# Early, approximate next state for the recurrence: a second set of accumulator columns, with new h_pre and h_rnd buffers and their semaphores on PE, ACT and DVE

A Trainium2 kernel in raw Bass, reviewed for correctness before it was run.

## The reference

~~~python
import numpy as np
import jax
import jax.numpy as jnp
def _softmax(x, axis=-1):
    return jax.nn.softmax(x, axis=axis)
def _gelu(x):
    return jax.nn.gelu(x, approximate=True)
def _silu(x):
    return jax.nn.silu(x)
def _sigmoid(x):
    return jax.nn.sigmoid(x)
def _layernorm(x, axis=-1, eps=1e-05):
    m = jnp.mean(x, axis=axis, keepdims=True)
    v = jnp.var(x, axis=axis, keepdims=True)
    return (x - m) / jnp.sqrt(v + eps)
def _scatter_add(tgt, idx, src, axis=0):
    return tgt.at[idx].add(src)
def _segment_sum(src, seg, n):
    return jax.ops.segment_sum(src, seg, n)
kernel_name = 'mk_cond_resid_d2_seqx_r4_5b225a'
def setup_inputs(seed: int=0):
    np.random.seed(seed)
    _w = jnp.asarray
    def _rec_inputs():
        import jax
        import jax.numpy as jnp
        _rk = jax.random.key(seed)
        x = -0.0002928 + 1 * jax.random.normal(jax.random.fold_in(_rk, 1), (2, 1024, 256), jnp.float32)
        _lenS = 1024 - jax.random.randint(jax.random.fold_in(_rk, 7), (2,), 0, max(1, 1024 // 4) + 1, jnp.int32)
        _lenS2 = 1024 - jax.random.randint(jax.random.fold_in(_rk, 8), (2,), 0, max(1, 1024 // 4) + 1, jnp.int32)
        cond_1024 = -0.00356592 + 0.997978 * jax.random.normal(jax.random.fold_in(_rk, 11), (2, 256), jnp.float32)
        return (x, cond_1024)
    x, cond_1024 = _rec_inputs()
    def _L0_cond_setup():
        import jax, jax.numpy as jnp
        import numpy as np
        B, T, D = (128, 32, 256)
        ADA, INTER, RANK = (256, 256, 8)
        LN_EPS = 1e-05
        def _layernorm(x, g, b):
            mu = jnp.mean(x, axis=-1, keepdims=True)
            var = jnp.var(x, axis=-1, keepdims=True)
            return (x - mu) * jax.lax.rsqrt(var + LN_EPS) * g + b
        key = jax.random.key(seed)
        ks = jax.random.split(key, 9)
        return {'x': jax.random.normal(ks[0], (B, T, D), dtype=jnp.float32), 'ada_emb': jax.random.normal(ks[1], (B, ADA), dtype=jnp.float32), 'base_layer': jax.random.normal(ks[2], (D, D), dtype=jnp.float32), 'w1': jax.random.normal(ks[3], (ADA, INTER), dtype=jnp.float32) * 0.02, 'b1': jnp.zeros((INTER,), dtype=jnp.float32), 'w2': jax.random.normal(ks[4], (INTER, 2 * D * RANK), dtype=jnp.float32) * 0.02, 'b2': jnp.zeros((2 * D * RANK,), dtype=jnp.float32), 'ln_g': jnp.ones((ADA,), dtype=jnp.float32), 'ln_b': jnp.zeros((ADA,), dtype=jnp.float32)}
    _L0_cond_all = _L0_cond_setup()
    _L0_cond_in = {k: v for k, v in _L0_cond_all.items() if k in ('base_layer', 'w1', 'b1', 'w2', 'b2', 'ln_g', 'ln_b')}
    del _L0_cond_all
    def _L1_cond_setup():
        import jax, jax.numpy as jnp
        import numpy as np
        N, T, D, H = (64, 128, 256, 256)
        key = jax.random.key(seed)
        k1, k2, k3, k4 = jax.random.split(key, 4)
        x = jax.random.normal(k1, (N, T, D), dtype=jnp.float32)
        h0 = jax.random.normal(k2, (N, H), dtype=jnp.float32)
        Wx = jax.random.normal(k3, (D, H), dtype=jnp.float32) / np.sqrt(D)
        Wh = jax.random.normal(k4, (H, H), dtype=jnp.float32) / np.sqrt(H)
        b = jnp.zeros((H,), dtype=jnp.float32)
        return {'x': x, 'h0': h0, 'Wx': Wx, 'Wh': Wh, 'b': b}
    _L1_cond_all = _L1_cond_setup()
    _L1_cond_in = {k: v for k, v in _L1_cond_all.items() if k in ('Wx', 'Wh', 'b')}
    del _L1_cond_all
    return {'x': x, 'cond_1024': cond_1024, 'L0_cond_base_layer': _L0_cond_in['base_layer'], 'L0_cond_w1': _L0_cond_in['w1'], 'L0_cond_b1': _L0_cond_in['b1'], 'L0_cond_w2': _L0_cond_in['w2'], 'L0_cond_b2': _L0_cond_in['b2'], 'L0_cond_ln_g': _L0_cond_in['ln_g'], 'L0_cond_ln_b': _L0_cond_in['ln_b'], 'L1_cond_Wx': _L1_cond_in['Wx'], 'L1_cond_Wh': _L1_cond_in['Wh'], 'L1_cond_b': _L1_cond_in['b']}
def reference(x, cond_1024, L0_cond_base_layer, L0_cond_w1, L0_cond_b1, L0_cond_w2, L0_cond_b2, L0_cond_ln_g, L0_cond_ln_b, L1_cond_Wx, L1_cond_Wh, L1_cond_b):
    import jax
    import jax.numpy as jnp
    def _L0_cond_ref(x, ada_emb, base_layer, w1, b1, w2, b2, ln_g, ln_b):
        import jax, jax.numpy as jnp
        import numpy as np
        B, T, D = (128, 32, 256)
        ADA, INTER, RANK = (256, 256, 8)
        LN_EPS = 1e-05
        def _layernorm(x, g, b):
            mu = jnp.mean(x, axis=-1, keepdims=True)
            var = jnp.var(x, axis=-1, keepdims=True)
            return (x - mu) * jax.lax.rsqrt(var + LN_EPS) * g + b
        b, t, d = x.shape
        ae = _layernorm(ada_emb, ln_g, ln_b)
        h = jax.nn.gelu(ae @ w1 + b1, approximate=False)
        xw = h @ w2 + b2
        x_a, x_b = jnp.split(xw, 2, axis=-1)
        x_a = x_a.reshape(b, d, RANK)
        x_b = x_b.reshape(b, d, RANK)
        layer = base_layer[None, :, :] + jnp.einsum('bdr,bkr->bdk', x_a, x_b)
        out = jnp.einsum('btc,bco->bto', x, layer)
        return x + out
    def _L1_cond_ref(x, h0, Wx, Wh, b):
        import jax, jax.numpy as jnp
        import numpy as np
        N, T, D, H = (64, 128, 256, 256)
        xW = jnp.einsum('ntd,dh->nth', x, Wx) + b
        xW_t = jnp.swapaxes(xW, 0, 1)
        def step(prev_h, xw):
            next_h = jnp.tanh(prev_h @ Wh + xw)
            return (next_h, next_h)
        _, h_t = jax.lax.scan(step, h0, xW_t)
        return jnp.swapaxes(h_t, 0, 1)
    x = x + _L0_cond_ref(x, cond_1024, L0_cond_base_layer, L0_cond_w1, L0_cond_b1, L0_cond_w2, L0_cond_b2, L0_cond_ln_g, L0_cond_ln_b)
    x = x + _L1_cond_ref(x, cond_1024, L1_cond_Wx, L1_cond_Wh, L1_cond_b)
    return x
_drawn_inputs = setup_inputs
def setup_inputs(seed=0):
    import zlib
    import numpy as np
    out = dict(_drawn_inputs(seed))
    spreads = {'L0_cond_b1': (0.0, 0.8),
     'L0_cond_b2': (0.0, 0.1),
     'L0_cond_ln_g': (1.0, 0.6),
     'L0_cond_ln_b': (0.0, 0.8),
     'L1_cond_b': (0.0, 0.8)}
    factors = {'L1_cond_Wh': 5.885}
    for name, (base, spread) in spreads.items():
        noise = np.random.default_rng([zlib.crc32(name.encode()), seed]).standard_normal(out[name].shape)
        drawn = base * np.exp(spread * noise) if base else spread * noise
        out[name] = jnp.asarray(drawn.astype(out[name].dtype))
    for name, factor in factors.items():
        out[name] = (out[name] * factor).astype(out[name].dtype)
    return out
~~~

## The kernel before

This version passed the check below.

~~~python
from contextlib import ExitStack
import numpy as np
import concourse.bass as bass
from concourse import mybir
F32, F16 = mybir.dt.float32, mybir.dt.float16
ACT, ALU = mybir.ActivationFunctionType, mybir.AluOpType
P = 128
NB = 2
T = 1024
D = 256
NM = D // P
RANK = 8
COLS = NM * NB
BLOCK = 32
HALF = BLOCK // 2
NBLOCK = T // BLOCK
PAIRS = HALF // 2
SCALE = 256.0
LN_EPS = 1e-5
A, B = 0, 1
def cond_recurrence(nc, x, cond, base, w1, b1, w2, b2, ln_g, ln_b, wx, wh, b, out):
    ctx = ExitStack()
    with ctx:
        def sb(name, shape, dt=F32):
            return ctx.enter_context(nc.sbuf_tensor(name, shape, dt))
        def pb(name, shape, dt=F32):
            return ctx.enter_context(nc.psum_tensor(name, shape, dt))
        def sem(name):
            return ctx.enter_context(nc.semaphore(name))
        ident = sb("ident", [P, P])
        ident16 = sb("ident16", [P, P], F16)
        wh_f = sb("wh_f", [P, NM, D])
        wx_f = sb("wx_f", [P, NM, D])
        base_f = sb("base_f", [P, NM, D])
        w1_f = sb("w1_f", [P, NM, D])
        w2_f = sb("w2_f", [P, NM, 2 * D * RANK])
        wh_s = sb("wh_s", [P, 2, NM, D], F16)
        wx_s = sb("wx_s", [P, 2, NM, D], F16)
        lay_f = sb("lay_f", [P, NB, NM, D])
        lay_s = sb("lay_s", [P, 2, NB, NM, D], F16)
        b_row = sb("b_row", [1, D])
        b_rest = sb("b_rest", [1, D])
        b_parts = sb("b_parts", [1, 3, D], F16)
        b_w = sb("b_w", [3, D], F16)
        ones = sb("ones", [3, PAIRS * NB], F16)
        cond_r = sb("cond_r", [NB, D])
        cond_n = sb("cond_n", [NB, D])
        cond_c = sb("cond_c", [P, COLS])
        stats = sb("stats", [NB, 6])
        mv = sb("mv", [NB, 2])
        veps = sb("veps", [NB, 1])
        rstd = sb("rstd", [NB, 2])
        warm = sb("warm", [NB, 1])
        vec_r = sb("vec_r", [3 * NM, P])
        vec_c = sb("vec_c", [P, 3, NM])
        ae = sb("ae", [P, NM, NB])
        hid = sb("hid", [P, NM, NB])
        hid_s = sb("hid_s", [P, NM, 2, NB], F16)
        w2_s = sb("w2_s", [P, 2, NM, 2 * D * RANK], F16)
        ab_sum = sb("ab_sum", [P, 4, RANK, NB])
        b2_c = sb("b2_c", [P, 4, RANK])
        ab_f = sb("ab_f", [P, 4, NB, RANK])
        ab_st = sb("ab_st", [P, 4, NB, 4, RANK], F16)
        ab_t = sb("ab_t", [NB * 4 * RANK, 4, P], F16)
        x_in = sb("x_in", [P, P])
        x_f = sb("x_f", [P, BLOCK, NM, NB])
        x_s = sb("x_s", [P, 2, BLOCK, NM, NB], F16)
        y_new = sb("y_new", [P, BLOCK, NM, NB])
        y_cur = sb("y_cur", [P, BLOCK, NM, NB])
        y_s = sb("y_s", [P, 2, BLOCK, NM, NB], F16)
        h_f = sb("h_f", [P, BLOCK, COLS])
        h_hi = sb("h_hi", [P, 2, NM, NB], F16)
        h_lo = sb("h_lo", [P, 2, NM, NB], F16)
        o_sum = sb("o_sum", [P, HALF * COLS])
        o_row = sb("o_row", [HALF * COLS, P])
        acc = [[pb(f"acc{half}{par}", [P, 512]) for par in range(2)] for half in range(2)]
        p_x = pb("p_x", [P, 512])
        p_y = pb("p_y", [P, 512])
        p_o = pb("p_o", [P, 512])
        p_ab = pb("p_ab", [P, 4 * P], F16)
        s_cond, s_vec, s_w1, s_b2, s_base = sem("s_cond"), sem("s_vec"), sem("s_w1"), sem("s_b2"), sem("s_base")
        s_w2 = [sem(f"s_w2_{n}") for n in range(4 * NM)]
        s_wh, s_wx, s_b, s_bw = sem("s_wh"), sem("s_wx"), sem("s_b"), sem("s_bw")
        s_ident = sem("s_ident")
        s_ones = sem("s_ones")
        s_hi = sem("s_hi")
        s_split = sem("s_split")
        s_bparts = sem("s_bparts")
        s_var = sem("s_var")
        s_sqrt = sem("s_sqrt")
        s_norm = sem("s_norm")
        s_turn0 = sem("s_turn0")
        s_condc = sem("s_condc")
        s_vecc = sem("s_vecc")
        s_ae = sem("s_ae")
        s_hmm = sem("s_hmm")
        s_hid = sem("s_hid")
        s_hidhi = sem("s_hidhi")
        s_w2hi = sem("s_w2hi")
        s_w2lo = sem("s_w2lo")
        s_abcol = sem("s_abcol")
        s_abst = sem("s_abst")
        s_abt = sem("s_abt")
        s_abts = sem("s_abts")
        s_lmm = sem("s_lmm")
        s_lay = sem("s_lay")
        s_layhi = sem("s_layhi")
        s_layer = sem("s_layer")
        s_link = sem("s_link")
        s_sum = [sem("s_sumA"), sem("s_sumB")]
        s_hhi = [sem("s_hhiA"), sem("s_hhiB")]
        s_hf = [sem("s_hfA"), sem("s_hfB")]
        s_hlo = [sem("s_hloA"), sem("s_hloB")]
        s_xload = sem("s_xload")
        s_xfree = sem("s_xfree")
        s_xturn = sem("s_xturn")
        s_xsplit = sem("s_xsplit")
        s_ymm = sem("s_ymm")
        s_ysplit = sem("s_ysplit")
        s_osum = sem("s_osum")
        s_oturn = sem("s_oturn")
        s_orow = sem("s_orow")
        s_store = sem("s_store")
        s_ofree = sem("s_ofree")
        s_own = sem("s_own")
        W2_PIECES = [(q, k) for q in range(4) for k in range(NM)]
        def tile_of_ab(q):
            return slice(q * P * RANK, (q + 1) * P * RANK)
        x_rows = x.rearrange("b t (m p) -> t m b p", p=P)
        out_rows = out.rearrange("b t (m p) -> t m b p", p=P)
        cols = lambda ap: ap.rearrange("p t m b -> p (t m b)")
        def take(eng, s, n):
            eng.wait_ge(s, n)
            eng.sem_clear(s)
        PARTS = [(0, 0), (1, 0), (0, 1), (1, 1)]
        LAYER = [(bb, mo, ki, pw, px) for bb in range(NB) for mo in range(NM) for ki in range(NM) for pw, px in PARTS]
        INPUT = [(par, mo, ki, pw, py) for par in range(2)
                 for mo, ki, pw, py in [(mo, None, 0, 0) for mo in range(NM)]
                 + [(mo, ki, pw, py) for mo in range(NM) for ki in range(NM) for pw, py in PARTS]]
        PAUSES = 4
        block = ctx.enter_context(nc.Block())
        @block.sync
        def _(sync):
            sync.dma_start(cond_r[:, :], cond).then_inc(s_cond, 16)
            for n, v in enumerate((ln_g, ln_b, b1)):
                sync.dma_start(vec_r[n * NM:(n + 1) * NM, :], v.rearrange("(m p) -> m p", p=P)).then_inc(s_vec, 16)
            sync.dma_start(w1_f[:, :, :], w1.rearrange("(k p) n -> p k n", p=P)).then_inc(s_w1, 16)
            for n, (q, k) in enumerate(W2_PIECES):
                sync.dma_start(w2_f[:, k, tile_of_ab(q)], w2[k * P:(k + 1) * P, tile_of_ab(q)]).then_inc(s_w2[n], 16)
            sync.dma_start(base_f[:, :, :], base.rearrange("(k p) n -> p k n", p=P)).then_inc(s_base, 16)
            sync.dma_start(x_in[:, :], x_rows[0:BLOCK]).then_inc(s_xload, 16)
            sync.dma_start(wh_f[:, :, :], wh.rearrange("(k p) n -> p k n", p=P)).then_inc(s_wh, 16)
            sync.dma_start(wx_f[:, :, :], wx.rearrange("(k p) n -> p k n", p=P)).then_inc(s_wx, 16)
            sync.wait_ge(s_xfree, 1)
            sync.dma_start(x_in[:, :], x_rows[BLOCK:2 * BLOCK]).then_inc(s_xload, 16)
            sync.sem_inc(s_ofree, 1)
            def store(q, t0, more=True):
                sync.wait_ge(s_orow, q + 1)
                sync.dma_start(out_rows[t0], o_row[:, :]).then_inc(s_store, 16)
                sync.wait_ge(s_store, (q + 1) * 16)
                if more:
                    sync.sem_inc(s_ofree, 1)
            with sync.Fori(0, NBLOCK - 2) as i:
                sync.wait_ge(s_xfree, i + 2)
                sync.dma_start(x_in[:, :], x_rows[bass.ds((i + 2) * BLOCK, BLOCK)]).then_inc(s_xload, 16)
                for half in range(2):
                    store(i * 2 + half, bass.ds(i * BLOCK + half * HALF, HALF))
            for q in range(2 * (NBLOCK - 2), 2 * NBLOCK):
                store(q, slice(q * HALF, (q + 1) * HALF), more=q < 2 * NBLOCK - 1)
        @block.gpsimd
        def _(pool):
            nc.gpsimd.memset(ident[:, :], 0.0).then_inc(s_ident, 1)
            nc.gpsimd.memset(ident16[:, :], 0.0).then_inc(s_ident, 1)
            nc.gpsimd.memset(ones[:, :], 1.0).then_inc(s_ones, 1)
            pool.wait_ge(s_ident, 2)
            for e in (ident, ident16):
                nc.gpsimd.affine_select(out=e[:, :], in_=e[:, :], compare_op=ALU.not_equal, fill=1.0,
                                        base=0, pattern=[[-1, P]], channel_multiplier=1).then_inc(s_ident, 1)
            pool.dma_start(b_row[:, :], b.rearrange("(a n) -> a n", a=1)).then_inc(s_b, 16)
            pool.dma_start(b2_c[:, :, :], b2.rearrange("(q p r) -> p q r", q=4, r=RANK)).then_inc(s_b2, 16)
            def step(n, ins):
                ins.then_inc(s_bparts, 1)
                pool.wait_ge(s_bparts, n)
            pool.wait_ge(s_b, 16)
            step(1, nc.gpsimd.tensor_scalar(b_row[:, :], b_row[:, :], SCALE, None, ALU.mult))
            step(2, nc.gpsimd.tensor_copy(b_parts[:, 0, :], b_row[:, :]))
            step(3, nc.gpsimd.tensor_sub(b_rest[:, :], b_row[:, :], b_parts[:, 0, :]))
            step(4, nc.gpsimd.tensor_copy(b_parts[:, 1, :], b_rest[:, :]))
            step(5, nc.gpsimd.tensor_sub(b_parts[:, 2, :], b_rest[:, :], b_parts[:, 1, :]))
            pool.dma_start(b_w[:, :], b_parts[0:1, :, :]).then_inc(s_bw, 16)
        @block.tensor
        def _(pe):
            def turn_x():
                take(pe, s_xload, 16)
                nc.tensor.transpose(p_x[:, 0:P], x_in[:, :], ident[:, :]).then_inc(s_xturn, 1)
            def turn_out():
                take(pe, s_osum, 1)
                nc.tensor.transpose(p_o[0:HALF * COLS, 0:P], o_sum[:, :], ident[:, :]).then_inc(s_oturn, 1)
            def layer_products(todo):
                py = p_y[:, 0:P].rearrange("p (t m b) -> p t m b", m=NM, b=NB)
                for bb, mo, ki, pw, px in todo:
                    last = nc.tensor.matmul(py[:, :, mo, bb], lay_s[:, pw, bb, ki, mo * P:(mo + 1) * P],
                                            x_s[:, px, :, ki, bb], start=(bb, mo, ki, pw, px) == LAYER[0],
                                            stop=True, skip_group_check=True)
                return last
            def input_products(half, todo):
                for par, mo, ki, pw, py in todo:
                    dst = acc[half][par][:, 0:PAIRS * COLS].rearrange("p (t m b) -> p t m b", m=NM, b=NB)[:, :, mo, :]
                    out_channels = slice(mo * P, (mo + 1) * P)
                    if ki is None:
                        nc.tensor.matmul(dst, b_w[:, out_channels], ones[:, :], start=mo == 0, stop=True,
                                         skip_group_check=True)
                    else:
                        t0 = half * HALF + par
                        nc.tensor.matmul(dst, wx_s[:, pw, ki, out_channels], y_s[:, py, t0:t0 + HALF - 1:2, ki, :],
                                         start=False, stop=True, skip_group_check=True)
            def share(todo, k):
                n = len(todo) // PAUSES
                return todo[k * n:(k + 1) * n]
            def chain_step(half, u):
                par = u % 2
                dst = acc[half][par][:, (u // 2) * COLS:(u // 2 + 1) * COLS]
                pe.wait_ge(s_hhi[half], u + 1)
                for pw in (1, 0):
                    for mo in reversed(range(NM)):
                        for ki in reversed(range(NM)):
                            nc.tensor.matmul(dst[:, mo * NB:(mo + 1) * NB], wh_s[:, pw, ki, mo * P:(mo + 1) * P],
                                             h_hi[:, par, ki, :], start=False, stop=True, skip_group_check=True)
                pe.wait_ge(s_hlo[half], u + 1)
                for mo in range(NM):
                    for ki in range(NM):
                        last = nc.tensor.matmul(dst[:, mo * NB:(mo + 1) * NB], wh_s[:, 0, ki, mo * P:(mo + 1) * P],
                                                h_lo[:, par, ki, :], start=False, stop=True, skip_group_check=True)
                last.then_inc(s_sum[half], 1)
            def half_a(first=False):
                for u in range(HALF):
                    chain_step(A, u)
                    if first and u == 0:
                        input_products(A, INPUT[len(INPUT) // 2:])
                    if not first and u == 1:
                        turn_out()
                    if 2 <= u < 2 + PAUSES:
                        input_products(B, share(INPUT, u - 2))
                pe.sem_clear(s_hhi[A])
                pe.sem_clear(s_hlo[A])
            def half_b(last=False):
                for u in range(HALF):
                    chain_step(B, u)
                    if u == 1:
                        turn_out()
                    if last:
                        continue
                    if u == 0:
                        turn_x()
                    if u == 4:
                        take(pe, s_xsplit, 1)
                    if 4 <= u < 4 + PAUSES:
                        product = layer_products(share(LAYER, u - 4))
                    if u == 3 + PAUSES:
                        product.then_inc(s_ymm, 1)
                    if u == HALF - PAUSES:
                        take(pe, s_ysplit, 1)
                    if u >= HALF - PAUSES:
                        input_products(A, share(INPUT, u - (HALF - PAUSES)))
                pe.sem_clear(s_hhi[B])
                pe.sem_clear(s_hlo[B])
            pe.wait_ge(s_ident, 4)
            pe.wait_ge(s_cond, 16)
            for k in range(NM):
                nc.tensor.transpose(p_x[:, k * NB:(k + 1) * NB], cond_r[:, k * P:(k + 1) * P], ident[0:NB, 0:NB])
            pe.wait_ge(s_vec, 48)
            nc.tensor.transpose(p_x[:, 64:64 + 3 * NM], vec_r[:, :], ident[0:3 * NM, 0:3 * NM]).then_inc(s_turn0, 1)
            pe.wait_ge(s_norm, 1)
            for k in range(NM):
                last = nc.tensor.transpose(p_y[:, k * NB:(k + 1) * NB], cond_n[:, k * P:(k + 1) * P],
                                           ident[0:NB, 0:NB])
            last.then_inc(s_turn0, 1)
            pe.wait_ge(s_ae, 1)
            pe.wait_ge(s_w1, 16)
            for mo in range(NM):
                for k in range(NM):
                    last = nc.tensor.matmul(p_o[:, mo * NB:(mo + 1) * NB], w1_f[:, k, mo * P:(mo + 1) * P],
                                            ae[:, k, :], start=k == 0, stop=k == NM - 1)
            last.then_inc(s_hmm, 1)
            pe.wait_ge(s_hid, 1)
            for n, (q, k) in enumerate(W2_PIECES):
                if n == 6:
                    turn_x()
                for pw, ready in ((0, s_w2hi), (1, s_w2lo)):
                    pe.wait_ge(ready, n + 1)
                    for r in range(RANK):
                        c = 64 + (q * RANK + r) * 2 * NB
                        w = w2_s[:, pw, k, tile_of_ab(q)].rearrange("p (d r) -> p r d", r=RANK)
                        last = nc.tensor.matmul(p_y[:, c:c + 2 * NB], w[:, r, :],
                                                hid_s[:, k].rearrange("p s b -> p (s b)"),
                                                start=n == 0 and pw == 0 and r == 0, stop=True, skip_group_check=True)
            last.then_inc(s_abcol, 1)
            pe.wait_ge(s_abst, 1)
            for q in range(4):
                last = nc.tensor.transpose(p_ab[0:NB * 4 * RANK, q * P:(q + 1) * P],
                                           ab_st[:, q].rearrange("p b s r -> p (b s r)"), ident16[:, :])
            last.then_inc(s_abt, 1)
            pe.wait_ge(s_abts, 1)
            for bb in range(NB):
                rows = slice(bb * 4 * RANK, (bb + 1) * 4 * RANK)
                for k in range(NM):
                    last = nc.tensor.matmul(acc[A][bb][:, k * D:(k + 1) * D], ab_t[rows, k, :],
                                            ab_t[rows, 2:4, :].rearrange("p k d -> p (k d)"), start=k == 0, stop=True,
                                            skip_group_check=True)
                last.then_inc(s_lmm, 1)
            take(pe, s_xsplit, 1)
            for bb in range(NB):
                pe.wait_ge(s_layer, bb + 1)
                product = layer_products([p for p in LAYER if p[0] == bb])
            product.then_inc(s_ymm, 1)
            take(pe, s_ysplit, 1)
            pe.wait_ge(s_split, 2)
            pe.wait_ge(s_bw, 16)
            pe.wait_ge(s_ones, 1)
            input_products(A, INPUT[:len(INPUT) // 2])
            half_a(first=True)
            with pe.Fori(0, NBLOCK - 1):
                half_b()
                half_a()
            half_b(last=True)
            turn_out()
        @block.scalar
        def _(act):
            def give_h(n, src, func, scale, last=False):
                half, par, slot = (n // HALF) % 2, n % 2, (n - 1) % BLOCK
                if not last:
                    nc.scalar.activation(h_hi[:, par].rearrange("p m b -> p (m b)"), src, func,
                                         scale=scale).then_inc(s_hhi[half], 1)
                nc.scalar.activation(h_f[:, slot, :], src, func, scale=scale).then_inc(s_hf[half], 1)
            def half_block(half, last=False):
                for u in range(HALF):
                    act.wait_ge(s_sum[half], u + 1)
                    give_h(half * HALF + u + 1, acc[half][u % 2][:, (u // 2) * COLS:(u // 2 + 1) * COLS],
                           ACT.Tanh, 1.0 / SCALE, last=last and u == HALF - 1)
                act.sem_clear(s_sum[half])
            act.wait_ge(s_var, 1)
            nc.scalar.activation(rstd[:, 1:2], veps[:, :], ACT.Sqrt).then_inc(s_sqrt, 1)
            nc.scalar.activation(warm[:, :], veps[:, :], ACT.Gelu)
            act.wait_ge(s_hmm, 1)
            act.wait_ge(s_vecc, 1)
            for m in range(NM):
                for dst in (hid_s[:, m, 0, :], hid[:, m, :]):
                    last = nc.scalar.activation(dst, p_o[:, m * NB:(m + 1) * NB], ACT.Gelu, bias=vec_c[:, 2, m:m + 1])
            last.then_inc(s_hidhi, 1)
            def high(dst, src, s):
                act.wait_ge(s, 16)
                nc.scalar.activation(dst[:, 0].rearrange("p k n -> p (k n)"),
                                     src[:, :, :].rearrange("p k n -> p (k n)"), ACT.Copy,
                                     scale=SCALE).then_inc(s_hi, 1)
            for n, (q, k) in enumerate(W2_PIECES):
                act.wait_ge(s_w2[n], 16)
                nc.scalar.copy(w2_s[:, 0, k, tile_of_ab(q)], w2_f[:, k, tile_of_ab(q)]).then_inc(s_w2hi, 1)
            high(wh_s, wh_f, s_wh)
            high(wx_s, wx_f, s_wx)
            for bb in range(NB):
                act.wait_ge(s_lay, bb + 1)
                nc.scalar.copy(lay_s[:, 0, bb].rearrange("p k n -> p (k n)"),
                               lay_f[:, bb].rearrange("p k n -> p (k n)")).then_inc(s_layhi, 1)
            act.wait_ge(s_condc, 1)
            give_h(0, cond_c[:, :], ACT.Copy, 1.0)
            half_block(A)
            with act.Fori(0, NBLOCK - 1):
                half_block(B)
                half_block(A)
            half_block(B, last=True)
        @block.vector
        def _(dve):
            def split_x_high():
                take(dve, s_xturn, 1)
                nc.vector.tensor_copy(cols(x_f[:, :, :, :]), p_x[:, 0:P]).then_inc(s_xfree, 1)
                nc.vector.tensor_copy(cols(x_s[:, 0]), p_x[:, 0:P]).then_inc(s_own, 1)
            def split_x_low():
                dve.wait_ge(s_own, 1)
                nc.vector.tensor_sub(cols(x_s[:, 1]), p_x[:, 0:P], cols(x_s[:, 0])).then_inc(s_xsplit, 1)
            def finish_y():
                take(dve, s_ymm, 1)
                nc.vector.scalar_tensor_tensor(cols(y_new[:, :, :, :]), cols(x_f[:, :, :, :]), 2.0, p_y[:, 0:P],
                                               ALU.mult, ALU.add).then_inc(s_own, 1)
            def split_y_high():
                dve.wait_ge(s_own, 2)
                nc.vector.tensor_copy(cols(y_s[:, 0]), cols(y_new[:, :, :, :])).then_inc(s_own, 1)
            def split_y_low():
                take(dve, s_own, 3)
                nc.vector.tensor_sub(cols(y_s[:, 1]), cols(y_new[:, :, :, :]), cols(y_s[:, 0])).then_inc(s_ysplit, 1)
            def keep_y():
                nc.vector.tensor_copy(cols(y_cur[:, :, :, :]), cols(y_new[:, :, :, :])).then_inc(s_own, 1)
                take(dve, s_own, 1)
            def sum_out(half):
                steps = slice(half * HALF, (half + 1) * HALF)
                nc.vector.tensor_add(o_sum[:, :], cols(y_cur[:, steps]),
                                     h_f[:, steps, :].rearrange("p t c -> p (t c)")).then_inc(s_osum, 1)
            def row_out():
                take(dve, s_oturn, 1)
                take(dve, s_ofree, 1)
                nc.vector.tensor_copy(o_row[:, :], p_o[0:HALF * COLS, 0:P]).then_inc(s_orow, 1)
            def chain_step(half, u):
                par, slot = u % 2, (half * HALF + u - 1) % BLOCK
                dve.wait_ge(s_hf[half], u + 1)
                nc.vector.tensor_sub(h_lo[:, par].rearrange("p m b -> p (m b)"), h_f[:, slot, :],
                                     h_hi[:, par].rearrange("p m b -> p (m b)")).then_inc(s_hlo[half], 1)
            def half_a(first=False):
                for u in range(HALF):
                    chain_step(A, u)
                    if first:
                        continue
                    if u == 0:
                        sum_out(B)
                    if u == 2:
                        keep_y()
                    if u == 3:
                        row_out()
                dve.sem_clear(s_hf[A])
            def half_b(last=False):
                for u in range(HALF):
                    chain_step(B, u)
                    if u == 0:
                        sum_out(A)
                    if u == 3:
                        row_out()
                    if last:
                        continue
                    if u == 1:
                        split_x_high()
                    if u == 2:
                        split_x_low()
                    if u == 8:
                        finish_y()
                    if u == 9:
                        split_y_high()
                    if u == 10:
                        split_y_low()
                dve.sem_clear(s_hf[B])
            count = [0]
            def linked(ins):
                count[0] += 1
                ins.then_inc(s_link, 1)
                dve.wait_ge(s_link, count[0])
            dve.wait_ge(s_cond, 16)
            linked(nc.vector.bn_stats(stats[:, :], cond_r[:, :]))
            linked(nc.vector.bn_aggr(mv[:, :], stats[:, :]))
            linked(nc.vector.tensor_scalar(veps[:, :], mv[:, 1:2], LN_EPS, None, ALU.add))
            dve.sem_inc(s_var, 1)
            dve.wait_ge(s_sqrt, 1)
            linked(nc.vector.reciprocal(rstd[:, 0:1], rstd[:, 1:2]))
            linked(nc.vector.tensor_scalar(rstd[:, 1:2], rstd[:, 0:1], rstd[:, 0:1], veps[:, 0:1], ALU.mult, ALU.mult))
            linked(nc.vector.tensor_scalar(rstd[:, 1:2], rstd[:, 1:2], -0.5, 1.5, ALU.mult, ALU.add))
            linked(nc.vector.tensor_mul(rstd[:, 0:1], rstd[:, 0:1], rstd[:, 1:2]))
            nc.vector.tensor_scalar(cond_n[:, :], cond_r[:, :], mv[:, 0:1], rstd[:, 0:1],
                                    ALU.subtract, ALU.mult).then_inc(s_norm, 1)
            dve.wait_ge(s_turn0, 1)
            nc.vector.tensor_copy(cond_c[:, :], p_x[:, 0:COLS]).then_inc(s_condc, 1)
            nc.vector.tensor_copy(vec_c[:, :, :].rearrange("p v m -> p (v m)"),
                                  p_x[:, 64:64 + 3 * NM]).then_inc(s_vecc, 1)
            dve.wait_ge(s_vecc, 1)
            dve.wait_ge(s_turn0, 2)
            for k in range(NM):
                last = nc.vector.tensor_scalar(ae[:, k, :], p_y[:, k * NB:(k + 1) * NB], vec_c[:, 0, k:k + 1],
                                               vec_c[:, 1, k:k + 1], ALU.mult, ALU.add)
            last.then_inc(s_ae, 1)
            dve.wait_ge(s_hidhi, 1)
            nc.vector.tensor_sub(hid_s[:, :, 1, :], hid[:, :, :], hid_s[:, :, 0, :]).then_inc(s_hid, 1)
            def low(dst, src, n):
                dve.wait_ge(s_hi, n + 1)
                nc.vector.scalar_tensor_tensor(
                    dst[:, 1].rearrange("p k n -> p (k n)"), src[:, :, :].rearrange("p k n -> p (k n)"), SCALE,
                    dst[:, 0].rearrange("p k n -> p (k n)"), ALU.mult, ALU.subtract).then_inc(s_split, 1)
            for n, (q, k) in enumerate(W2_PIECES):
                dve.wait_ge(s_w2hi, n + 1)
                nc.vector.tensor_sub(w2_s[:, 1, k, tile_of_ab(q)], w2_f[:, k, tile_of_ab(q)],
                                     w2_s[:, 0, k, tile_of_ab(q)]).then_inc(s_w2lo, 1)
            split_x_high()
            split_x_low()
            dve.wait_ge(s_b2, 16)
            dve.wait_ge(s_abcol, 1)
            pab = p_y[:, 64:64 + 4 * RANK * 2 * NB].rearrange("p (c s b) -> p s c b", s=2, b=NB)
            linked(nc.vector.tensor_add(ab_sum[:, :, :, :].rearrange("p q r b -> p (q r) b"), pab[:, 1],
                                        b2_c[:, :, :].rearrange("p q r -> p (q r)").unsqueeze(2)
                                        .broadcast_to([P, 4 * RANK, NB])))
            for bb in range(NB):
                last = nc.vector.tensor_add(ab_f[:, :, bb, :], ab_sum[:, :, :, bb],
                                            pab[:, 0, :, bb].rearrange("p (q r) -> p q r", r=RANK))
            linked(last)
            for ab, (hi, lo) in enumerate(((slice(0, 2), slice(2, 4)), (slice(0, 4, 2), slice(1, 4, 2)))):
                q = slice(2 * ab, 2 * ab + 2)
                st = ab_st[:, q].rearrange("p q b s r -> p (q b) s r")
                full = ab_f[:, q].rearrange("p q b r -> p (q b) r").unsqueeze(2).broadcast_to([P, 2 * NB, 2, RANK])
                linked(nc.vector.tensor_copy(st[:, :, hi, :], full))
                last = nc.vector.tensor_sub(st[:, :, lo, :], full, st[:, :, hi, :])
            last.then_inc(s_abst, 1)
            low(wh_s, wh_f, 0)
            dve.wait_ge(s_abt, 1)
            nc.vector.tensor_copy(ab_t[:, :, :].rearrange("p q d -> p (q d)"),
                                  p_ab[0:NB * 4 * RANK, :]).then_inc(s_abts, 1)
            low(wx_s, wx_f, 1)
            dve.wait_ge(s_base, 16)
            for bb in range(NB):
                dve.wait_ge(s_lmm, bb + 1)
                nc.vector.tensor_add(lay_f[:, bb].rearrange("p k n -> p (k n)"),
                                     base_f[:, :, :].rearrange("p k n -> p (k n)"), acc[A][bb][:, :]).then_inc(s_lay, 1)
            for bb in range(NB):
                dve.wait_ge(s_layhi, bb + 1)
                nc.vector.tensor_sub(lay_s[:, 1, bb].rearrange("p k n -> p (k n)"),
                                     lay_f[:, bb].rearrange("p k n -> p (k n)"),
                                     lay_s[:, 0, bb].rearrange("p k n -> p (k n)")).then_inc(s_layer, 1)
            finish_y()
            split_y_high()
            split_y_low()
            keep_y()
            half_a(first=True)
            with dve.Fori(0, NBLOCK - 1):
                half_b()
                half_a()
            half_b(last=True)
            dve.wait_ge(s_hf[A], 1)
            sum_out(B)
            row_out()
def kernel(x, cond_1024, L0_cond_base_layer, L0_cond_w1, L0_cond_b1, L0_cond_w2, L0_cond_b2, L0_cond_ln_g,
           L0_cond_ln_b, L1_cond_Wx, L1_cond_Wh, L1_cond_b):
    import concourse.bacc as bacc
    from concourse.bass_utils import run_bass_kernel_spmd
    ins = dict(x=x, cond=cond_1024, base=L0_cond_base_layer, w1=L0_cond_w1, b1=L0_cond_b1, w2=L0_cond_w2,
               b2=L0_cond_b2, ln_g=L0_cond_ln_g, ln_b=L0_cond_ln_b, wx=L1_cond_Wx, wh=L1_cond_Wh, b=L1_cond_b)
    nc = bacc.Bacc("TRN2", target_bir_lowering=False, num_devices=1)
    arrays, args = {}, {}
    for name, a in ins.items():
        a = np.ascontiguousarray(a)
        arrays[f"{name}_dram"] = a
        args[name] = nc.dram_tensor(f"{name}_dram", a.shape, mybir.dt.from_np(a.dtype), kind="ExternalInput").ap()
    args["out"] = nc.dram_tensor("out_dram", (NB, T, D), F32, kind="ExternalOutput").ap()
    cond_recurrence(nc, **args)
    r = run_bass_kernel_spmd(nc, [arrays], core_ids=[0])
    return r.results[0]["out_dram"]
~~~

## The change

The change shortens the serial path of the tanh recurrence. Each accumulator bank holds its step columns twice: set 0 collects the full sum, and set 1 collects a sum that leaves out the low-order product and is therefore ready earlier. ACT turns set 1 into `h_pre`, so the next step's products can start before the full state exists. The full state `h_f` comes from set 0, and `h_lo = h_f - h_pre` corrects the early products, so the stored result keeps its precision.

~~~diff
--- before.py
+++ after.py
@@ -41,9 +41,9 @@
         b_row = sb("b_row", [1, D])
         b_rest = sb("b_rest", [1, D])
         b_parts = sb("b_parts", [1, 3, D], F16)
         b_w = sb("b_w", [3, D], F16)
-        ones = sb("ones", [3, PAIRS * NB], F16)
+        ones = sb("ones", [3, 2 * PAIRS * NB], F16)
         cond_r = sb("cond_r", [NB, D])
         cond_n = sb("cond_n", [NB, D])
         cond_c = sb("cond_c", [P, COLS])
         stats = sb("stats", [NB, 6])
@@ -68,9 +68,10 @@
         y_new = sb("y_new", [P, BLOCK, NM, NB])
         y_cur = sb("y_cur", [P, BLOCK, NM, NB])
         y_s = sb("y_s", [P, 2, BLOCK, NM, NB], F16)
         h_f = sb("h_f", [P, BLOCK, COLS])
-        h_hi = sb("h_hi", [P, 2, NM, NB], F16)
+        h_pre = sb("h_pre", [P, 2, NM, NB], F16)
+        h_rnd = sb("h_rnd", [P, 2, NM, NB], F16)
         h_lo = sb("h_lo", [P, 2, NM, NB], F16)
         o_sum = sb("o_sum", [P, HALF * COLS])
         o_row = sb("o_row", [HALF * COLS, P])
         acc = [[pb(f"acc{half}{par}", [P, 512]) for par in range(2)] for half in range(2)]
@@ -107,9 +108,11 @@
         s_layhi = sem("s_layhi")
         s_layer = sem("s_layer")
         s_link = sem("s_link")
         s_sum = [sem("s_sumA"), sem("s_sumB")]
-        s_hhi = [sem("s_hhiA"), sem("s_hhiB")]
+        s_presum = [sem("s_presumA"), sem("s_presumB")]
+        s_hpre = [sem("s_hpreA"), sem("s_hpreB")]
+        s_hrnd = [sem("s_hrndA"), sem("s_hrndB")]
         s_hf = [sem("s_hfA"), sem("s_hfB")]
         s_hlo = [sem("s_hloA"), sem("s_hloB")]
         s_xload = sem("s_xload")
         s_xfree = sem("s_xfree")
@@ -202,37 +205,51 @@
                     last = nc.tensor.matmul(py[:, :, mo, bb], lay_s[:, pw, bb, ki, mo * P:(mo + 1) * P],
                                             x_s[:, px, :, ki, bb], start=(bb, mo, ki, pw, px) == LAYER[0],
                                             stop=True, skip_group_check=True)
                 return last
+            def columns(half, par):
+                return acc[half][par][:, 0:2 * PAIRS * COLS].rearrange("p (s t m b) -> p s t m b", s=2, m=NM, b=NB)
+            def twice(ap):
+                return ap.unsqueeze(1).broadcast_to([ap.shape[0], 2] + list(ap.shape[1:]))
             def input_products(half, todo):
                 for par, mo, ki, pw, py in todo:
-                    dst = acc[half][par][:, 0:PAIRS * COLS].rearrange("p (t m b) -> p t m b", m=NM, b=NB)[:, :, mo, :]
+                    dst = columns(half, par)[:, :, :, mo, :]
                     out_channels = slice(mo * P, (mo + 1) * P)
                     if ki is None:
                         nc.tensor.matmul(dst, b_w[:, out_channels], ones[:, :], start=mo == 0, stop=True,
                                          skip_group_check=True)
                     else:
                         t0 = half * HALF + par
-                        nc.tensor.matmul(dst, wx_s[:, pw, ki, out_channels], y_s[:, py, t0:t0 + HALF - 1:2, ki, :],
+                        nc.tensor.matmul(dst, wx_s[:, pw, ki, out_channels],
+                                         twice(y_s[:, py, t0:t0 + HALF - 1:2, ki, :]),
                                          start=False, stop=True, skip_group_check=True)
             def share(todo, k):
                 n = len(todo) // PAUSES
                 return todo[k * n:(k + 1) * n]
-            def chain_step(half, u):
+            def chain_step(half, u, last=False):
                 par = u % 2
-                dst = acc[half][par][:, (u // 2) * COLS:(u // 2 + 1) * COLS]
-                pe.wait_ge(s_hhi[half], u + 1)
-                for pw in (1, 0):
-                    for mo in reversed(range(NM)):
-                        for ki in reversed(range(NM)):
-                            nc.tensor.matmul(dst[:, mo * NB:(mo + 1) * NB], wh_s[:, pw, ki, mo * P:(mo + 1) * P],
-                                             h_hi[:, par, ki, :], start=False, stop=True, skip_group_check=True)
+                both = columns(half, par)[:, :, u // 2]
+                tiles = [(mo, ki) for mo in range(NM) for ki in range(NM)]
+                def w(pw, mo, ki):
+                    return wh_s[:, pw, ki, mo * P:(mo + 1) * P]
+                def onto(dst, weights, h):
+                    return nc.tensor.matmul(dst, weights, h, start=False, stop=True, skip_group_check=True)
+                pe.wait_ge(s_hpre[half], u + 1)
+                for mo, ki in tiles:
+                    onto(both[:, :, mo, :], w(1, mo, ki), twice(h_pre[:, par, ki, :]))
+                for mo, ki in tiles[:3]:
+                    onto(both[:, 0, mo, :], w(0, mo, ki), h_pre[:, par, ki, :])
+                if not last:
+                    pe.wait_ge(s_hrnd[half], u + 1)
+                    for mo, ki in tiles:
+                        pre = onto(both[:, 1, mo, :], w(0, mo, ki), h_rnd[:, par, ki, :])
+                    pre.then_inc(s_presum[half], 1)
+                for mo, ki in tiles[3:]:
+                    onto(both[:, 0, mo, :], w(0, mo, ki), h_pre[:, par, ki, :])
                 pe.wait_ge(s_hlo[half], u + 1)
-                for mo in range(NM):
-                    for ki in range(NM):
-                        last = nc.tensor.matmul(dst[:, mo * NB:(mo + 1) * NB], wh_s[:, 0, ki, mo * P:(mo + 1) * P],
-                                                h_lo[:, par, ki, :], start=False, stop=True, skip_group_check=True)
-                last.then_inc(s_sum[half], 1)
+                for mo, ki in tiles:
+                    full = onto(both[:, 0, mo, :], w(0, mo, ki), h_lo[:, par, ki, :])
+                full.then_inc(s_sum[half], 1)
             def half_a(first=False):
                 for u in range(HALF):
                     chain_step(A, u)
                     if first and u == 0:
@@ -240,13 +257,14 @@
                     if not first and u == 1:
                         turn_out()
                     if 2 <= u < 2 + PAUSES:
                         input_products(B, share(INPUT, u - 2))
-                pe.sem_clear(s_hhi[A])
+                pe.sem_clear(s_hpre[A])
+                pe.sem_clear(s_hrnd[A])
                 pe.sem_clear(s_hlo[A])
             def half_b(last=False):
                 for u in range(HALF):
-                    chain_step(B, u)
+                    chain_step(B, u, last=last and u == HALF - 1)
                     if u == 1:
                         turn_out()
                     if last:
                         continue
@@ -261,9 +279,10 @@
                     if u == HALF - PAUSES:
                         take(pe, s_ysplit, 1)
                     if u >= HALF - PAUSES:
                         input_products(A, share(INPUT, u - (HALF - PAUSES)))
-                pe.sem_clear(s_hhi[B])
+                pe.sem_clear(s_hpre[B])
+                pe.sem_clear(s_hrnd[B])
                 pe.sem_clear(s_hlo[B])
             pe.wait_ge(s_ident, 4)
             pe.wait_ge(s_cond, 16)
             for k in range(NM):
@@ -325,20 +344,29 @@
             half_b(last=True)
             turn_out()
         @block.scalar
         def _(act):
+            def give_pre(n, src, func, scale):
+                nc.scalar.activation(h_pre[:, n % 2].rearrange("p m b -> p (m b)"), src, func,
+                                     scale=scale).then_inc(s_hpre[(n // HALF) % 2], 1)
             def give_h(n, src, func, scale, last=False):
-                half, par, slot = (n // HALF) % 2, n % 2, (n - 1) % BLOCK
+                half = (n // HALF) % 2
+                nc.scalar.activation(h_f[:, (n - 1) % BLOCK, :], src, func, scale=scale).then_inc(s_hf[half], 1)
                 if not last:
-                    nc.scalar.activation(h_hi[:, par].rearrange("p m b -> p (m b)"), src, func,
-                                         scale=scale).then_inc(s_hhi[half], 1)
-                nc.scalar.activation(h_f[:, slot, :], src, func, scale=scale).then_inc(s_hf[half], 1)
+                    nc.scalar.activation(h_rnd[:, n % 2].rearrange("p m b -> p (m b)"), src, func,
+                                         scale=scale).then_inc(s_hrnd[half], 1)
             def half_block(half, last=False):
                 for u in range(HALF):
+                    final = last and u == HALF - 1
+                    n = half * HALF + u + 1
+                    both = acc[half][u % 2][:, 0:2 * PAIRS * COLS].rearrange("p (s t c) -> p s t c", s=2, c=COLS)[:, :, u // 2]
+                    if not final:
+                        act.wait_ge(s_presum[half], u + 1)
+                        give_pre(n, both[:, 1], ACT.Tanh, 1.0 / SCALE)
                     act.wait_ge(s_sum[half], u + 1)
-                    give_h(half * HALF + u + 1, acc[half][u % 2][:, (u // 2) * COLS:(u // 2 + 1) * COLS],
-                           ACT.Tanh, 1.0 / SCALE, last=last and u == HALF - 1)
+                    give_h(n, both[:, 0], ACT.Tanh, 1.0 / SCALE, last=final)
                 act.sem_clear(s_sum[half])
+                act.sem_clear(s_presum[half])
             act.wait_ge(s_var, 1)
             nc.scalar.activation(rstd[:, 1:2], veps[:, :], ACT.Sqrt).then_inc(s_sqrt, 1)
             nc.scalar.activation(warm[:, :], veps[:, :], ACT.Gelu)
             act.wait_ge(s_hmm, 1)
@@ -361,8 +389,9 @@
                 act.wait_ge(s_lay, bb + 1)
                 nc.scalar.copy(lay_s[:, 0, bb].rearrange("p k n -> p (k n)"),
                                lay_f[:, bb].rearrange("p k n -> p (k n)")).then_inc(s_layhi, 1)
             act.wait_ge(s_condc, 1)
+            give_pre(0, cond_c[:, :], ACT.Copy, 1.0)
             give_h(0, cond_c[:, :], ACT.Copy, 1.0)
             half_block(A)
             with act.Fori(0, NBLOCK - 1):
                 half_block(B)
@@ -401,9 +430,9 @@
             def chain_step(half, u):
                 par, slot = u % 2, (half * HALF + u - 1) % BLOCK
                 dve.wait_ge(s_hf[half], u + 1)
                 nc.vector.tensor_sub(h_lo[:, par].rearrange("p m b -> p (m b)"), h_f[:, slot, :],
-                                     h_hi[:, par].rearrange("p m b -> p (m b)")).then_inc(s_hlo[half], 1)
+                                     h_pre[:, par].rearrange("p m b -> p (m b)")).then_inc(s_hlo[half], 1)
             def half_a(first=False):
                 for u in range(HALF):
                     chain_step(A, u)
                     if first:
~~~

## The check

The check is the build for the chip, then a run in the instruction-level simulator with its race detector on. The run must end, and the outputs must be finite and agree with the reference within bounds. The ways it can end:

A. it passes
B. a data race: two accesses to the same memory (SBUF, PSUM or DRAM) that nothing orders, a PSUM bank conflict among them
C. a semaphore race: a wait that different increments can meet, or an increment or clear that is not ordered with a wait and can change what the wait sees
D. deadlock or hang: instructions wait on each other for ever, whether the build finds the cycle, the simulator stops, or the run times out
E. NaN or inf turns up in an output or on the way
F. wrong values: finite, but they differ from the reference by more than the check allows
G. a read of memory that was never written or still holds another tile's data, or an access out of bounds
H. the build refuses the kernel: no space, an operand or instruction that the hardware rules do not allow, or a check of the builder such as low-precision accumulation
I. the chip stops the program with an error

## The review, before the run

**PSUM banks, the highest risk.** `acc[half][par]` is one bank. `columns` places both sets in it: set 0 in fp32 columns 0–31 and set 1 in 32–63. For step u, PE signals `pre.then_inc(s_presum[half], 1)` after the last set-1 product.

With no further wait, PE then issues `for mo, ki in tiles[3:]`, which is one matmul into `both[:, 0, ...]`. After `s_hlo` it issues four more matmuls into the same bank.

ACT wakes on `act.wait_ge(s_presum[half], u + 1)` and runs `give_pre(n, both[:, 1], ...)`, reading that bank on the same 128 partitions. Nothing orders this read against the five set-0 writes. The next ordering event is `s_sum`, which comes after both.

The time overlap is real. `s_hlo` depends on `h_f`, which ACT issues before `h_rnd`. After `s_hrnd`, PE still has four set-1 matmuls to run before the presum, so `h_lo` is probably ready by then. PE keeps writing while ACT reads.

The columns are disjoint, but the Trainium skill's "PSUM — Partial Sum Buffer" page says that does not help. Two engines on one bank and quadrant collide whichever columns they touch.

The old code avoided this. ACT read bank `u % 2` only after that step's final matmul, while PE wrote the other parity. All eight banks are allocated, so set 1 has no bank of its own. The overlap first occurs at step 0 of the first `half_a`.

**Other accumulator ordering: safe.** PE returns to a bank two steps later, after `s_hrnd` and `s_hlo` of the intervening state. Those follow ACT's reads. `input_products` for the other half starts at u = 2 or u = 12, also after them.

**Written bits: safe.** The `mo == 0` bias matmul has `start=True` and clears the bank. The `mo == 1` bias overwrites clear bits, and later matmuls accumulate. Bias and input products cover both sets.

**Buffers: safe.**
- `h_pre` parity n is rewritten after the presum of step n+1. By then PE has finished step n, including its wait for DVE's `h_lo`.
- `h_rnd` and `h_lo` are rewritten only after `s_sum` of step n+1.
- DVE reads `h_pre` behind `s_hf`. ACT issues `h_pre` earlier, as it did `h_hi` before.

**Counts.** Each half gives 16 increments of `s_hpre` and `s_hrnd`: one from the previous half's u = 15 (or the initial copies) and 15 from its own steps. PE waits up to 16 and clears. The next increment depends on later PE sums. `s_presum` is cleared after ACT has consumed it. No circular wait appears: pre(n), sum(n), h_f(n), h_rnd(n), presum(n+1).

**Final half, doubtful.** With `last=True`, PE skips `pe.wait_ge(s_hrnd[half], 16)`, yet ACT still makes the sixteenth increment at n = 31. PE then runs `pe.sem_clear(s_hrnd[B])`. Its `s_hlo` wait only covers `h_f`, which ACT issues before `h_rnd`. The clear is therefore not ordered after that increment. This is a second possible report, but at the very end of the run.

**Shapes: safe.** `ones` is [3, 32] and the bias output is 2·8·2 = 32 elements. `twice` gives [P, 2, 8, 2] or [P, 2, 2] with a zero step, which matches the destinations. ACT reads [P, 4] into [P, 4]. All operands lie inside their tensors.

**Numerics.** Set 0 sums `wlo*h_pre + whi*h_pre + whi*h_lo`. `h_lo` now also carries the early-sum error, perhaps 1e-3 on unsaturated units. Its fp16 rounding is then a few 1e-7, and the omitted `wlo*h_lo` stays near fp32 noise for preactivations of about 17. The recurrence is sensitive, so some risk remains.

**Least trust:** the set-0 matmuls issued after `s_presum`, beside ACT's set-1 read of the same bank.

A 0.15, B 0.62, C 0.09, D 0.01, E 0.01, F 0.06, G 0.01, H 0.04, I 0.01.

Forecast: B.

## The result

The version failed with a data race.

~~~text
PsumBankConflict: PSUM bank conflict (core 0): Activation READ(acc00) and the earlier PE WRITE(acc00) both use PSUM bank 0, partitions 0-31, and nothing orders them: the earlier instruction is PE instruction #212 and engine Activation is only synchronized with PE instructions through #207. Two engines may not access one 2048-byte PSUM bank within the same 32-partition quadrant at the same time, reads included and whether or not their bytes overlap (here partitions 0-127 on PE and 0-127 on Activation): the bank is one single-ported RAM per partition and the hardware does not arbitrate. On trn2 the NEFF runs to completion and NRT reports TRAINIUM_NC_ERROR_TYPE_PSUM_COLLISION (NRT_EXEC_COMPLETED_WITH_ERR, code 1004), a colliding read can return corrupted data and a colliding Activation or DVE write is mostly dropped; measured for every pairing of a PE write, an Activation read or write and a DVE read or write in one block, clean across quadrants and across banks. Order the two with a semaphore wait, or put them on different banks. (neuron-cc's scheduler fences such pairs, in a pass concourse does not run; Tile serializes the accesses to each PSUM bank.)
Prior Instruction I-412 :  PE Matmult out=[dt.float32@acc00_set+2:[[512, 128], [1, 2]]] in=[dt.float16@h_lo_set+2:[[8, 128], [1, 2]], dt.float16@wh_s_set+384:[[1024, 128], [1, 128]]] start_tensor_calc=False stop_tensor_calc=True tile_size=(128, 128) tile_position=(0, 0)  update:S[s_sumA]++1
Current Instruction I-1841 : ACT Activation wait:S[s_presumA]>=1 out=[dt.float16@h_pre_set+4:[[8, 128], [1, 4]]] in=[dt.float32@acc00_set+32:[[512, 128], [1, 4]], 0, 0.00390625, 0] func=ActivationFunctionType.Tanh  update:S[s_hpreA]++1
~~~

## Why

**The fault.** The change puts both column sets of a step in one PSUM tensor. `columns` takes `acc[half][par][:, 0:2 * PAIRS * COLS]`, so set 0 lies in fp32 columns 0–31 and set 1 in 32–63 of the same 2 KiB bank.

PE signals set 1 with `pre.then_inc(s_presum[half], 1)` and then goes on writing set 0 of that bank. It issues one matmul from `for mo, ki in tiles[3:]:` and, after `pe.wait_ge(s_hlo[half], u + 1)`, four with `h_lo`. Only the last of these carries `full.then_inc(s_sum[half], 1)`.

ACT waits for less: `act.wait_ge(s_presum[half], u + 1)`, then `give_pre(n, both[:, 1], ACT.Tanh, 1.0 / SCALE)`. Its wait for `s_sum` comes only after that read. So the five PE writes and the ACT read have no order between them.

**The message, counted out.**
- The ACT input `acc00_set+32` is set 1, t = 0, of `acc[A][0]`. The output `h_pre_set+4` is parity 1, so n is odd. The wait is `s_presumA>=1`. Together these give u = 0 in a half A.
- The PE output `acc00_set+2` is set 0, t = 0, mo = 1. `wh_s_set+384` is pw = 0, ki = 1, mo = 1 (256 + 128), and `h_lo_set+2` is parity 0, ki = 1. With `S[s_sumA]++1`, this is the last matmul of the same step.
- ACT is synchronized through #207, and the write is #212. The gap of five equals one `tiles[3:]` matmul plus four `h_lo` matmuls.

The columns do not overlap. The tool objects to the shared bank and partitions, and its message says so. The earlier version had ACT read a step's accumulator columns only behind `s_sum`, when that step's writes were finished and PE's next products went to another bank.

**Repair.** None is shown. The smallest is to move `act.wait_ge(s_sum[half], u + 1)` above the `give_pre` call (not run). ACT then reads only after #212 and its counterparts. This cures the ordering but gives up the early start for which set 1 was added.

A repair that keeps `h_pre` ahead of the full sum puts a PE wait for the new `h_pre` after the presum and before `tiles[3:]` (not run):

~~~python
if not last:
    if u < HALF - 1:
        pe.wait_ge(s_hpre[half], u + 2)
    else:
        pe.wait_ge(s_hpre[1 - half], 1)
~~~

The branch is needed because n = 16 and n = 32 increment the other half's semaphore. ACT can supply the increment, since the presum precedes the wait, so no cycle arises. PE stands idle during ACT's read. Whether any speed remains is not shown.

Moving set 1 to banks of its own would also separate the engines, but the eight PSUM tensors already occupy the eight banks (`p_ab`, used only in the setup, takes 1 KiB of its bank). A matmul into both sets would also have to be split in two.

**Unrelated lines.** The wider `ones`, `twice`, the `h_rnd` buffer and DVE's subtraction of `h_pre` play no part in this report.

**Not settled.** The run stopped at this conflict. In the final half, `chain_step(..., last=True)` skips the wait for the sixteenth `s_hrnd[B]` increment, and `pe.sem_clear(s_hrnd[B])` follows. By the code, nothing orders that clear after the increment, and neither repair above changes this. A wait for 16 before the clear would (not run). The numerical result of the new split is also unknown.

## On a chip

It can do harm on a chip. The Trainium skill's page "PSUM — Partial Sum Buffer" reports that overlapping TensorE writes and ScalarE reads of one bank and quadrant, disjoint columns included, raise the collision error (status 1004) and mostly return wrong data to the reader. How often this four-column read really coincides with one of the five matmuls is not shown.

## The review in hindsight

The review was right, in both letter and place. The deciding step was to list what PE still issues after `pre.then_inc(s_presum[half], 1)` and to compare that with the wait ACT makes just before `give_pre`. It counted five set-0 writes, and the tool's #207 and #212 agree. It then asked about banks, not bytes, and named step 0 of a half A, as the message does.

One argument was weaker than its wording. "The time overlap is real" rests on "`h_lo` is probably ready by then", which no line shows. The forecast did not need it, because a missing order between two engines on one bank and quadrant is enough for the tool.

The concern about `pe.sem_clear(s_hrnd[B])` follows from the code, but the run stopped before it could be tested.

## What to carry to other kernels

When a change signals a result before the producer has finished with its PSUM bank, list every later instruction that touches that bank and find what orders each one against the new reader. Disjoint columns do not separate two engines; look for different banks, different quadrants, or a semaphore wait that orders the read against each of those instructions, not just against the ones before the signal. Before splitting an accumulator into an early and a late part, count the free banks, and if the early part must share one, check what keeps the producer from writing there during the read.
